# A change to a kernel

A Trainium2 kernel in raw Bass. Each change is traced through the code before it is run; then its result is given, and at the end why.

## The inputs

The reference program's inputs, by name, type and shape:

~~~text
x: float32 [50000, 128]
src: int32 [25000]
dst: int32 [25000]
edge_type_9: int32 [25000]
edge_weight1: float32 [25000, 1]
L0_gnn_W: float32 [128, 256]
L1_gnn_bn0_gamma: float32 [128]
L1_gnn_bn0_beta: float32 [128]
L1_gnn_W1: float32 [128, 128]
L1_gnn_b1: float32 [128]
L1_gnn_bn1_gamma: float32 [128]
L1_gnn_bn1_beta: float32 [128]
L1_gnn_W2: float32 [128, 128]
L1_gnn_b2: float32 [128]
L1_gnn_bn2_gamma: float32 [128]
L1_gnn_bn2_beta: float32 [128]
L2_gnn_W: float32 [128, 128]
L2_gnn_b: float32 [128]
L3_gnn_W_msg: float32 [128, 128]
L3_gnn_b_msg: float32 [128]
L3_gnn_edge_embed: float32 [9, 128]
L3_gnn_W_ih: float32 [384, 128]
L3_gnn_W_hh: float32 [384, 128]
L3_gnn_b_ih: float32 [384]
L3_gnn_b_hh: float32 [384]
~~~

## The kernel

This version passes the check below. Parts that the changes do not touch are left out, as marked.

~~~python
import numpy as np
import concourse.bass as bass
from concourse import mybir
N_NODES, N_EDGES, F = 50000, 25000, 128
P = 128
STEPS = 49
NT = 8
ET = 4
NODE_TILES, EDGE_TILES = STEPS * NT, STEPS * ET
NPAD, EPAD = NODE_TILES * P, EDGE_TILES * P
W1C = F + 4
NTYPES = 9
# ... lines 13 to 19 stand in the diff
class Stage:
    def __init__(self, nc, name, per):
        self.sem = nc.alloc_semaphore(name)
        self.per = per
    def before(self, phase):
        return sum(STEPS * self.per.get(p, 0) for p in PHASES[:PHASES.index(phase)])
    def at(self, phase, step, k=None):
        per = self.per[phase]
        return step * per + (self.before(phase) + (per if k is None else k))
    def end(self, phase):
        return self.before(phase) + STEPS * self.per.get(phase, 0)
class Slots:
    def __init__(self, nc, name, per, n):
        own = [nc.alloc_semaphore(f"{name}{s}") for s in range(n)]
        self.sems = own * (4 // n)
# ... lines 35 to 37 left out
    def at(self, phase, q, s, back=0):
        q, s = q + (s - back) // 4 if (s - back) // 4 else q, (s - back) % 4
        per = 16 * self.per[phase]
        return q * (per * (4 // self.n)) + (self.before(phase, s) + per * (s // self.n + 1))
    def end(self, phase, s):
        return self.before(phase, s) + 16 * self.per.get(phase, 0) * len(range(s % self.n, STEPS, self.n))
def steps(eng, *stages):
    longest = max(lag for lag, _ in stages)
    first = (4 + longest + 3) // 4
    def turn(t):
        for lag, body in stages:
            if 0 <= t - lag < STEPS:
                body(t - lag, (t - lag) // 4, (t - lag) % 4)
    for t in range(4 * first):
        turn(t)
    with eng.Fori(first, STEPS // 4) as group:
        for i in range(4):
            for lag, body in stages:
                back = (i - lag) // 4
                body(group * 4 + (i - lag), group + back if back else group, (i - lag) % 4)
    for t in range(STEPS - 1, STEPS + longest):
        turn(t)
def early(step, n):
    return isinstance(step, int) and step < n
def build(nc, x, gidx_d, dst_d, nxt_d, typ_d, wgt_d, dstrow_d, WaT, WbT, W1, W2, WL2T, WmT, WihT, WhhT,
# ... lines 63 to 66 left out
    add, sub, mul, mx, eq = ALU.add, ALU.subtract, ALU.mult, ALU.max, ALU.is_equal
    def sb(name, shape, dt=f32):
        return nc.alloc_sbuf_tensor(name, shape, dt)
# ... lines 70 to 80 left out
    iota_lo, iota_hi = sb("iota_lo", [P, P]), sb("iota_hi", [P, NODE_TILES])
# ... lines 82 to 84 left out
    emb_sb, bmsg_sb = sb("emb_sb", [NTYPES, F]), sb("bmsg_sb", [NTYPES, F])
# ... lines 86 to 93 left out
    hi_f, lo_f = sb("hi_f", [P, EDGE_TILES]), sb("lo_f", [P, EDGE_TILES])
# ... lines 95 to 97 left out
    drow = [sb(f"drow{s}", [P, 1 + ET * P], i32) for s in range(4)]
# ... lines 99 to 108 left out
    def four(name, shape, n, dt=f32):
        return [sb(f"{name}{s}", shape, dt) for s in range(n)] * (4 // n)
# ... lines 111 to 114 left out
    nstd, nrs, nbias = sb("nstd", [P, NT]), four("nrs", [P, NT], 2), four("nbias", [P, NT], 2)
    zb = four("z", [P, NT, F], 4)
    zT = four("zT", [P, NT * F], 2)
    yout = four("yout", [P, NT, W1C], 4)
    hbuf = four("hbuf", [P, NT, F + 1], 2)
    aT = four("aT", [P, NT * F], 2)
    rn = [sb(f"rn{g}", [P, 4 * P]) for g in range(2)]
    hmn = [sb(f"hmn{g}", [P, 4 * P]) for g in range(2)]
    upd = four("upd", [P, 2, 4 * P], 2)
    grow, srow = four("grow", [P, ET], 4, u32), four("srow", [P, ET], 2, u32)
    msg = [b[:, 0:ET, :] for b in zb]
    sel = [b[:, ET:2 * ET, :] for b in zb]
    msgw = [b[:, 0:ET, :] for b in yout]
# ... lines 128 to 142 stand in the diff
    tp_ps, y_ps, gram_ps = bank[0:2], bank[2:4], bank[7]
    deg_ps = bank[6]
    zT_ps, aT_ps, back_ps = bank[0], bank[2], [bank[3], bank[1]]
    r_ps, hn_ps, in_ps, u_ps = bank[4:8]
    D = DENSE
    loaded = Slots(nc, "loaded", {p: 1 for p in ["E0"] + D}, 4)
    agg_in = Slots(nc, "agg_in", {p: 1 for p in D}, 4)
    stored = Slots(nc, "stored", {p: 1 for p in D}, 4)
    gathered = Slots(nc, "gathered", {p: ET for p in EDGE}, 4)
    scattered = Slots(nc, "scattered", {p: ET for p in EDGE}, 2)
    drow_in = Slots(nc, "drow_in", {p: 1 for p in EDGE}, 4)
    idx_ok, srow_ok = (Stage(nc, n, {p: 1 for p in EDGE}) for n in ("idx_ok", "srow_ok"))
    cols_ok = Stage(nc, "cols_ok", {p: 3 for p in EDGE})
    estats = Stage(nc, "estats", {p: ET for p in LN_EDGE})
    emoments = Stage(nc, "emoments", {p: ET for p in LN_EDGE})
    ers_ok = Stage(nc, "ers_ok", {p: 1 for p in LN_EDGE})
    eww_ok = Stage(nc, "eww_ok", {p: 1 for p in EDGE})
    centred = Stage(nc, "centred", {p: ET for p in LN_EDGE})
    scaled = Stage(nc, "scaled", {"E1": ET, "E2": 1, "E4": ET})
# ... lines 162 to 177 stand in the diff
               "A3": ((MEAN, mean), (RSTD, rstd), (AGG, sqd), (SELF, dinv2)),
               "A5": ((AGG, sqd), (SELF, dinv2)), "A6": ((RSTD, rstd), (BIAS, mbias)),
               "A7": (), "A8": ((RSTD, rstd), (BIAS, mbias))}
    ncols_ok = Stage(nc, "ncols_ok", {p: len(COLUMNS[p]) for p in D})
    z_ok = Stage(nc, "z_ok", {p: NT for p in ("A1", "A3", "A6", "A8")})
    agg_ok = Stage(nc, "agg_ok", {"A1": NT, "A3": NT, "A5": NT, "A6": 2, "A7": 1})
    tp_done = Stage(nc, "tp_done", {"A1": 2, "A3": 2, "A5": 2, "A8": 4})
    zT_raw = Stage(nc, "zT_raw", {"A3": 2})
    zT_ok = Stage(nc, "zT_ok", {"A1": 2, "A3": 2, "A5": 2, "A8": 4})
    y_done = Stage(nc, "y_done", {"A1": 2, "A3": 2, "A5": 2, "A8": NT})
    y_raw = Stage(nc, "y_raw", {"A3": NT, "A5": NT, "A6": 2})
    y_ok = Stage(nc, "y_ok", {"A1": 2, "A3": 1, "A5": 1, "A6": 1, "A7": 1, "A8": 2})
    gelu_ok = Stage(nc, "gelu_ok", {"A7": 1})
# ... lines 191 to 193 left out
    nstd_ok = Stage(nc, "nstd_ok", {"A1": 1})
    nrs_ok = Stage(nc, "nrs_ok", {"A1": 1})
    nbias_ok = Stage(nc, "nbias_ok", {"A1": 1})
    h_ok = Stage(nc, "h_ok", {"A1": NT})
    gram_done = Stage(nc, "gram_done", {"A1": 1, "A3": 1, "A5": 1})
    gate_ok = Stage(nc, "gate_ok", {"A8": 4})
    hn_ok = Stage(nc, "hn_ok", {"A8": 2})
    nin_ok = Stage(nc, "nin_ok", {"A8": 2})
    tanh_ok = Stage(nc, "tanh_ok", {"A8": 2})
    hmn_ok = Stage(nc, "hmn_ok", {"A8": 2})
    zhn_ok = Stage(nc, "zhn_ok", {"A8": 2})
    nzh_ok = Stage(nc, "nzh_ok", {"A8": 2})
    back_done = Stage(nc, "back_done", {"A8": 2})
# ... lines 207 to 214 stand in the diff
    READY = 1
    W_DMAS, E_DMAS = 8 + 2 + 1 + 3, 6
    MOM_OF = {"E0": 0, "A6": 1, "A7": 2}
    WEIGHT_LAG = {"E0": 3, "E1": 3, "E2": 3, "E3": 4, "E4": 4}
    COEF_OF = {"A1": 0, "A3": 1, "A5": 2}
    SRC = {"E0": x, "E1": x1_d, "E2": t1_d, "E3": x2_d, "E4": x3_d}
    XIN = {"A1": x, "A3": x1_d, "A5": t1_d, "A6": x1_d, "A7": x2_d, "A8": x3_d}
    DIN = {"A1": agg_d, "A3": agg_d, "A5": agg_d, "A6": t2_d, "A7": agg_d, "A8": agg_d}
    OUT = {"A1": x1_d, "A3": t1_d, "A5": t2_d, "A6": x2_d, "A7": x3_d, "A8": out}
    EW = {"E0": wb, "E1": w1, "E2": w2, "E3": wl2}
    NW = {"A1": wa, "A3": w1, "A5": w2}
    def held(eng, semaphore, value):
# ... lines 227 to 233 stand in the diff
        for s in range(landed.n):
            held(eng, landed.sems[s], landed.end(last, s))
        if last in COEF_OF:
            held(eng, coef_ready, COEF_OF[last] + 1)
    with nc.Block() as block:
        @block.sync
        def _(sp):
            for a, b in ((gidx, gidx_d), (dst_i, dst_d), (nxt_i, nxt_d), (typ_i, typ_d), (wgt, wgt_d)):
                sp.dma_start(a[:], b).then_inc(edges_in, 16)
            sp.dma_start(vec[:], vecs).then_inc(edges_in, 16)
            for a, b in ((wa, WaT), (wb, WbT), (w1, W1), (w2, W2), (wl2, WL2T), (wm, WmT), (wih, WihT), (whh, WhhT)):
                sp.dma_start(a[:], b).then_inc(weights_in, 16)
            sp.dma_start(emb_sb[:], emb).then_inc(weights_in, 16)
            sp.dma_start(bmsg_sb[:], rows[3:4, :].to_broadcast([NTYPES, F])).then_inc(weights_in, 16)
            sp.dma_start(gb[:], gate_biases).then_inc(weights_in, 16)
            for i in range(3):
                sp.dma_start(row[:, i, :], rows[i:i + 1, :].to_broadcast([P, F])).then_inc(weights_in, 16)
            def transfers(ph):
# ... lines 252 to 254 left out
                def load(c, q, s):
                    if not early(c, 4):
                        if ph == "E0":
                            held(sp, nstats.sem, nstats.at(ph, c - 4))
                        else:
                            held(sp, y_ok.sem, y_ok.at(ph, c - 4))
                    sp.dma_start(xin[s][:], src[c]).then_inc(loaded.sems[s], 16)
                    if ph != "E0":
# ... lines 263 to 268 stand in the diff
                def store(c, q, s):
                    held(sp, y_ok.sem, y_ok.at(ph, c))
                    width = W1C if ph == "A1" else F
                    sp.dma_start(ov[c], yout[s][:, :, 0:width]).then_inc(stored.sems[s], 16)
                if ph == "E0":
                    steps(sp, (0, destinations), (1, load))
                elif ph in EDGE:
                    steps(sp, (0, destinations))
                elif ph == "A8":
# ... lines 278 to 284 stand in the diff
                sp.wait_ge(stored.sems[s], stored.end("A8", s))
        @block.gpsimd
        def _(pool):
            nc.gpsimd.memset(ident[:], 0.0).then_inc(consts, 1)
            nc.gpsimd.memset(ones[:], 1.0).then_inc(consts, 1)
            nc.gpsimd.iota(iota_lo[:], [[1, P]], base=0, channel_multiplier=0,
                           allow_small_or_imprecise_dtypes=True).then_inc(consts, 1)
            nc.gpsimd.iota(iota_hi[:], [[1, NODE_TILES]], base=0, channel_multiplier=0,
# ... lines 293 to 299 left out
            def edge(ph):
                table = SRC[ph]
                def gather(c, q, s):
                    if not early(c, 4):
                        held(pool, gathered.sems[s], gathered.at(ph, q, s, 4))
                        held(pool, seg_done.sem, seg_done.at(ph, c - 4))
                    nc.gpsimd.tensor_copy(grow[s][:], gidx[:, bass.ds(c * ET, ET)]).then_inc(idx_ok.sem, 1)
                    held(pool, idx_ok.sem, idx_ok.at(ph, c))
                    for k in range(ET):
                        to = msgw[s][:, k, :] if ph == "E1" else msg[s][:, k, :]
                        pool.indirect_dma_start(
                            out=to, out_offset=None, in_=table,
                            in_offset=bass.IndirectOffsetOnAxis(ap=grow[s][:, k:k + 1], axis=0),
                        ).then_inc(gathered.sems[s], 16)
                def scatter(c, q, s):
                    if not early(c, 2):
                        held(pool, scattered.sems[s], scattered.at(ph, q, s, 2))
                    nc.gpsimd.tensor_copy(srow[s][:], scat[:, bass.ds(c * ET, ET)]).then_inc(srow_ok.sem, 1)
                    held(pool, srow_ok.sem, srow_ok.at(ph, c))
                    held(pool, res_ok.sem, res_ok.at(ph, c))
                    for k in range(ET):
                        src = res[s][:, k, :]
                        pool.indirect_dma_start(
                            out=agg_d, out_offset=bass.IndirectOffsetOnAxis(ap=srow[s][:, k:k + 1], axis=0),
# ... lines 324 to 332 stand in the diff
                elif ph == "A6":
                    def body(c, q, s):
                        held(pool, agg_in.sems[s], agg_in.at("A6", q, s))
                        nc.gpsimd.tensor_tensor(din[s][:], din[s][:], a_row[2][:, None, :].to_broadcast([P, NT, F]),
                                                mul).then_inc(agg_ok.sem, 1)
                        held(pool, agg_ok.sem, agg_ok.at("A6", c, 1))
                        nc.gpsimd.tensor_tensor(din[s][:], din[s][:], c_row[2][:, None, :].to_broadcast([P, NT, F]),
                                                add).then_inc(agg_ok.sem, 1)
                    steps(pool, (0, body))
        @block.scalar
        def _(act):
# ... lines 344 to 350 left out
            def edge(ph):
                def std(c, q, s):
                    act.wait_ge(emoments.sem, emoments.at(ph, c))
                    root(estd[:], emv[:, :, 1]).then_inc(estd_ok.sem, 1)
                def middle(c, q, s):
                    if ph == "E3":
                        act.wait_ge(seg_ok.sem, seg_ok.at(ph, c))
                        if not early(c, 2):
                            act.wait_ge(out_done.sem, out_done.at(ph, c - 2))
                        nc.scalar.activation(act_in[s], segT[s], ACT.Gelu_apprx_tanh).then_inc(act_ok.sem, 1)
                    else:
                        act.wait_ge(seg_done.sem, seg_done.at(ph, c))
                        if not early(c, 2):
                            act.wait_ge(msg_done.sem, msg_done.at(ph, c - 1))
                        nc.scalar.copy(act_in[s], seg_ps[s][:]).then_inc(act_ok.sem, 1)
                        nc.scalar.copy(cnt[:], cnt_ps[0:NTYPES, :]).then_inc(act_ok.sem, 1)
                def result(c, q, s):
                    if not early(c, 2):
                        act.wait_ge(scattered.sems[s], scattered.at(ph, q, s, 2))
# ... lines 370 to 380 stand in the diff
                    act.wait_ge(agg_in.sems[s], agg_in.at(ph, q, s))
                    act.wait_ge(ncols_ok.sem, ncols_ok.at(ph, c))
                    for k in range(NT):
                        nc.scalar.mul(din[s][:, k, :], din[s][:, k, :], ncol[s][:, 2, k:k + 1]).then_inc(agg_ok.sem, 1)
                def rows(c, q, s, tiles=range(NT)):
                    act.wait_ge(loaded.sems[s], loaded.at(ph, q, s))
                    act.wait_ge(ncols_ok.sem, ncols_ok.at(ph, c))
                    if not early(c, 4):
                        last = tp_done if ph == "A8" else y_ok
                        act.wait_ge(last.sem, last.at(ph, c - 4))
# ... lines 391 to 393 left out
                def transposed(c, q, s):
                    if not early(c, 2):
                        act.wait_ge(y_done.sem, y_done.at(ph, c - 2))
                    for g in range(2):
                        cols = slice(g * 4 * F, (g + 1) * 4 * F)
# ... lines 399 to 402 left out
                        else:
                            ready_to = zT_raw if ph == "A3" else zT_ok
                            nc.scalar.activation(zT[s][:, cols], tp_ps[g][:], ACT.Relu).then_inc(ready_to.sem, 1)
                    if ph == "A3":
                        for g in range(2):
                            cols = slice(g * 4 * F, (g + 1) * 4 * F)
# ... lines 409 to 416 left out
                def std(c, q, s):
# ... lines 418 to 426 left out
                def gates(c, q, s, g):
# ... lines 428 to 430 left out
                    nc.scalar.activation(rn[g][:], r_ps[:], ACT.Sigmoid, bias=gb[:, 0:1]).then_inc(gate_ok.sem, 1)
# ... lines 432 to 435 left out
                def new(c, q, s, g):
                    act.wait_ge(nin_ok.sem, nin_ok.at(ph, c, g + 1))
                    nc.scalar.activation(rn[g][:], rn[g][:], ACT.Tanh, bias=gb[:, 2:3]).then_inc(tanh_ok.sem, 1)
                def turned(c, q, s, g):
# ... lines 440 to 442 left out
                    cols = slice(g * 4 * P, (g + 1) * 4 * P)
                    act.wait_ge(tp_done.sem, tp_done.at(ph, c, 2 * g + 1))
                    nc.scalar.copy(zT[s][:, cols], zT_ps[:]).then_inc(zT_ok.sem, 1)
                    act.wait_ge(tp_done.sem, tp_done.at(ph, c, 2 * g + 2))
                    nc.scalar.copy(aT[s][:, cols], aT_ps[:]).then_inc(zT_ok.sem, 1)
# ... lines 448 to 451 left out
                if ph == "A1":
                    steps(act, (4, std), (1, scale), (2, transposed), (4, norm))
                elif ph in ("A3", "A5"):
                    steps(act, (1, scale), (2, transposed))
                elif ph == "A6":
                    steps(act, (1, rows))
                elif ph == "A7":
                    steps(act, (1, gelu))
                else:
# ... lines 461 to 467 stand in the diff
                    if ph == "E0":
                        act.wait_ge(degs, 2)
                        nc.scalar.activation(sqd[:], sqd[:], ACT.Sqrt).then_inc(degs, 1)
                else:
# ... lines 472 to 480 left out
        def _(pe):
            pe.wait_ge(consts, 7)
            pe.wait_ge(weights_in, 16 * W_DMAS)
            def edge(ph):
                def message(c, q, s):
                    pe.wait_ge(act_ok.sem, act_ok.at(ph, c))
                    if not early(c, 1):
                        pe.wait_ge(seg_ok.sem, seg_ok.at(ph, c - 1))
                    nc.tensor.matmul(msg_ps[:], wm[:], act_in[s], start=True, stop=False)
                    nc.tensor.matmul(msg_ps[:], emb_sb[:], cnt[:], start=False, stop=True).then_inc(msg_done.sem, 1)
                def sums(c, q, s):
                    start = early(c, 1)
                    pe.wait_ge(sel_ok.sem, sel_ok.at(ph, c))
                    if ph in ("E1", "E2"):
                        pe.wait_ge(msg_ok.sem, msg_ok.at(ph, c))
                    elif ph == "E4":
                        pe.wait_ge(scaled.sem, scaled.at(ph, c))
                        pe.wait_ge(onehot_ok.sem, onehot_ok.at(ph, c))
                        if not start:
                            pe.wait_ge(act_ok.sem, act_ok.at(ph, c - 1))
                    else:
                        pe.wait_ge(centred.sem, centred.at(ph, c))
                    if not early(c, 2):
                        if ph == "E4":
                            pe.wait_ge(act_ok.sem, act_ok.at(ph, c - 2))
                        else:
                            pe.wait_ge(seg_ok.sem, seg_ok.at(ph, c - 2))
                    if ph == "E4":
                        for k in range(ET):
                            nc.tensor.matmul(cnt_ps[0:NTYPES, k * P:(k + 1) * P], onehot[s][:, k, :], sel[s][:, k, :],
                                             start=True, stop=True)
                    for k in range(ET):
# ... lines 513 to 524 stand in the diff
                    else:
                        pe.wait_ge(seg_ok.sem, seg_ok.at(ph, c))
                    if not early(c, 2):
                        pe.wait_ge(res_ok.sem, res_ok.at(ph, c - 2))
                    src = (act_in if ph == "E3" else segT)[s]
                    for k in range(ET):
                        o, i = out_ps[s][:, k * F:(k + 1) * F], src[:, k * P:(k + 1) * P]
                        last = nc.tensor.transpose(o, i, ident[:]) if ph == "E4" else \
                            nc.tensor.matmul(o, i, EW[ph][:], start=True, stop=True)
                    last.then_inc(out_done.sem, 1)
                if ph == "E4":
                    steps(pe, (3, message), (4, weight), (1, sums))
                else:
                    steps(pe, (WEIGHT_LAG[ph], weight), (1, sums))
            def dense(ph):
                def transposes(c, q, s):
                    for g in range(2):
                        if ph == "A5":
                            pe.wait_ge(loaded.sems[s], loaded.at(ph, q, s))
                        else:
                            pe.wait_ge(z_ok.sem, z_ok.at(ph, c, 4 * g + 4))
                        if not early(c, 1):
                            pe.wait_ge((zT_raw if ph == "A3" else zT_ok).sem,
                                       (zT_raw if ph == "A3" else zT_ok).at(ph, c - 1, g + 1))
                        for k in range(4 * g, 4 * g + 4):
                            src = xin[s] if ph == "A5" else zb[s]
                            last = nc.tensor.transpose(tp_ps[g][:, k % 4 * P:(k % 4 + 1) * P], src[:, k, :], ident[:])
                        last.then_inc(tp_done.sem, 1)
                def products(c, q, s):
                    for g in range(2):
# ... lines 555 to 561 left out
                        for k in range(4 * g, 4 * g + 4):
                            o = y_ps[g][:, k % 4 * F:(k % 4 + 1) * F]
                            nc.tensor.matmul(o, zT[s][:, k * P:(k + 1) * P], NW[ph][:], start=True, stop=False)
                            last = nc.tensor.matmul(o, ident[:], din[s][:, k, :], start=False, stop=True)
                        last.then_inc(y_done.sem, 1)
                def turn(c, q, s, g):
                    for i, (ps, rows) in enumerate(((zT_ps, zb[s]), (aT_ps, din[s]))):
                        if i == 0:
                            pe.wait_ge(z_ok.sem, z_ok.at(ph, c, 4 * g + 4))
                        else:
                            pe.wait_ge(agg_in.sems[s], agg_in.at(ph, q, s))
# ... lines 573 to 576 left out
                        for k in range(4):
                            last = nc.tensor.transpose(ps[:, k * P:(k + 1) * P], rows[:, 4 * g + k, :], ident[:])
                        last.then_inc(tp_done.sem, 1)
                def gate_products(c, q, s, g):
                    pe.wait_ge(zT_ok.sem, zT_ok.at(ph, c, 2 * g + 2))
                    h, a = (b[s][:, g * 4 * P:(g + 1) * 4 * P] for b in (zT, aT))
                    for ps, parts, reader, k in (
# ... lines 584 to 590 left out
                        for j, (w, x_, i) in enumerate(parts):
                            last = nc.tensor.matmul(ps[:], w[:, i * F:(i + 1) * F], x_, start=j == 0,
                                                    stop=j == len(parts) - 1)
                        last.then_inc(y_done.sem, 1)
                def back(c, q, s, g):
# ... lines 596 to 598 left out
                    for k in range(4):
                        last = nc.tensor.transpose(back_ps[g][:, k * F:(k + 1) * F], upd[s][:, g, k * P:(k + 1) * P],
                                                   ident[:])
                    last.then_inc(back_done.sem, 1)
                def half(body, g):
                    return lambda c, q, s: body(c, q, s, g)
                def gram(c, q, s):
                    if ph == "A1":
# ... lines 607 to 609 left out
                    r = hbuf[s] if ph == "A1" else yout[s]
                    for k in range(NT):
                        last = nc.tensor.matmul(gram_ps[:, 0:F + 1], r[:, k, 0:F], r[:, k, 0:F + 1],
                                                start=early(c, 1) and k == 0, stop=False,
                                                skip_group_check=True)
                    last.then_inc(gram_done.sem, 1)
                if ph == "A8":
                    steps(pe, (3, half(gate_products, 0)), (4, half(back, 0)), (4, half(back, 1)), (2, half(turn, 0)),
                          (3, half(gate_products, 1)), (2, half(turn, 1)))
                elif ph == "A1":
# ... lines 620 to 626 stand in the diff
                elif ph in ("A1", "A3", "A5", "A8"):
                    dense(ph)
                if ph in COEF_OF:
                    pe.wait_ge(coef, 9 * COEF_OF[ph] + 9)
                    nc.tensor.matmul(bank[6][:, 0:F], ones[:], diag_a[:], start=True, stop=True)
                    nc.tensor.matmul(bank[6][:, F:2 * F], ones[:], diag_c[:], start=True, stop=True).then_inc(coef_rows, 1)
        @block.vector
        def _(dve):
# ... lines 635 to 662 left out
            def moments(ph, c, rows_of):
# ... lines 664 to 666 left out
                if not early(c, 1):
# ... lines 668 to 670 left out
            def keep(ph, c):
                held(dve, nmoments.sem, nmoments.at(ph, c))
                v.tensor_copy(mean[:, bass.ds(c * NT, NT)], nmv[:, :, 0]).then_inc(kept.sem, 1)
                v.tensor_copy(rstd[:, bass.ds(c * NT, NT)], nmv[:, :, 1]).then_inc(kept.sem, 1)
            def edge(ph):
# ... lines 676 to 689 stand in the diff
                        return
                    raw = msgw[s] if ph == "E1" else msg[s]
                    dve.wait_ge(gathered.sems[s], gathered.at(ph, q, s))
                    for k in range(ET):
                        v.bn_stats(est[:, k, :], raw[:, k, 0:F]).then_inc(estats.sem, 1)
# ... lines 695 to 697 left out
                def front(c, q, s):
                    m = msg[s]
                    raw = msgw[s] if ph == "E1" else m
                    if ph not in LN_EDGE:
                        dve.wait_ge(gathered.sems[s], gathered.at(ph, q, s))
                    else:
                        dve.wait_ge(emoments.sem, emoments.at(ph, c))
                        if ph == "E1" and not early(c, 4):
                            dve.wait_ge(seg_done.sem, seg_done.at(ph, c - 4))
                        for k in range(ET):
                            v.tensor_scalar(m[:, k, :], raw[:, k, 0:F], emv[:, k, 0:1], 0.0, sub, mx)\
                                .then_inc(centred.sem, 1)
                        dve.wait_ge(estd_ok.sem, estd_ok.at(ph, c))
# ... lines 711 to 716 stand in the diff
                        v.tensor_copy(eww[:], raw[:, :, F]).then_inc(eww_ok.sem, 1)
                        v.tensor_copy(dinv_src[:, bass.ds(c * ET, ET)], raw[:, :, F])
                    elif ph == "E2":
                        v.tensor_copy(eww[:], ecol[s][:, 1, :]).then_inc(eww_ok.sem, 1)
                    elif ph == "E3":
                        v.tensor_tensor(eww[:], ers[:], ecol[s][:, 1, :], mul).then_inc(eww_ok.sem, 1)
                    else:
                        v.memset(eww[:], 1.0).then_inc(eww_ok.sem, 1)
                    if ph == "E1":
                        dve.wait_ge(centred.sem, centred.at(ph, c))
                        for k in range(ET):
                            v.scalar_tensor_tensor(m[:, k, :], m[:, k, :], ers[:, k:k + 1], a_row[0][:], mul, mul)\
# ... lines 729 to 732 left out
                    elif ph == "E2":
# ... lines 734 to 736 left out
                        v.tensor_tensor(m, m, c_row[1][:, None, :].to_broadcast([P, ET, F]), add)\
                            .then_inc(msg_ok.sem, 1)
                    elif ph == "E4":
                        dve.wait_ge(centred.sem, centred.at(ph, c))
                        for k in range(ET):
                            v.tensor_scalar(m[:, k, :], m[:, k, :], ers[:, k:k + 1], None, mul).then_inc(scaled.sem, 1)
                        if not early(c, 2):
                            dve.wait_ge(seg_done.sem, seg_done.at(ph, c - 2))
                        for k in range(ET):
                            v.tensor_scalar(onehot[s][:, k, :], iota_lo[:, 0:NTYPES], ecol[s][:, 2, k:k + 1], None, eq)\
                                .then_inc(onehot_ok.sem, 1)
                    dve.wait_ge(eww_ok.sem, eww_ok.at(ph, c))
                    if not early(c, 4):
                        held(dve, seg_done.sem, seg_done.at(ph, c - 4))
# ... lines 751 to 767 stand in the diff
                        dve.wait_ge(msg_done.sem, msg_done.at(ph, c))
                        ps = msg_ps
# ... lines 770 to 776 stand in the diff
                        if k > 0:
                            carry = segT[s][:, k * P - 1:k * P]
                            held(dve, seg_ok.sem, seg_ok.at(ph, c, k))
                        elif start:
                            carry = zero_col[:]
# ... lines 782 to 791 stand in the diff
                        keep(ph, c - 1)
                    dve.wait_ge(loaded.sems[s], loaded.at(ph, q, s))
# ... lines 794 to 800 stand in the diff
                    keep(ph, STEPS - 1)
            def dense(ph):
                def columns(c, q, s):
                    if not early(c, 4):
                        last = z_ok if ph == "A8" else y_ok
                        held(dve, last.sem, last.at(ph, c - 4))
                    for i, a in COLUMNS[ph]:
                        v.tensor_copy(ncol[s][:, i, :], a[:, bass.ds(c * NT, NT)]).then_inc(ncols_ok.sem, 1)
                def front(c, q, s):
                    if ph in ("A1", "A3"):
                        held(dve, ncols_ok.sem, ncols_ok.at(ph, c))
                        dve.wait_ge(loaded.sems[s], loaded.at(ph, q, s))
                        if not early(c, 4):
                            held(dve, tp_done.sem, tp_done.at(ph, c - 4))
                        for k in range(NT):
                            v.tensor_scalar(zb[s][:, k, :], xin[s][:, k, :], ncol[s][:, 0, k:k + 1],
                                            ncol[s][:, 1, k:k + 1], sub, mul).then_inc(z_ok.sem, 1)
                    if ph == "A7":
                        dve.wait_ge(agg_in.sems[s], agg_in.at(ph, q, s))
                        v.tensor_tensor(din[s][:], din[s][:], row[:, 2:3, :].to_broadcast([P, NT, F]), add)\
                            .then_inc(agg_ok.sem, 1)
                def back(c, q, s):
                    X, Dn, Y, z = xin[s], din[s], yout[s], zb[s]
                    if not early(c, 4):
                        held(dve, stored.sems[s], stored.at(ph, q, s, 4))
# ... lines 826 to 829 left out
                    if ph == "A1":
                        v.tensor_copy(Y[:, :, F:W1C], ncol[s][:, 3, :, None].to_broadcast([P, NT, 4]))
                        for g in range(2):
                            ks = slice(4 * g, 4 * g + 4)
                            dve.wait_ge(y_done.sem, y_done.at(ph, c, g + 1))
                            v.scalar_tensor_tensor(Y[:, ks, 0:F], y_ps[g][:].rearrange("p (k f) -> p k f", f=F), 0.0,
                                                   X[:, ks, :], mx, add).then_inc(y_ok.sem, 1)
                    if ph in ("A3", "A5"):
                        for k in range(NT):
                            dve.wait_ge(y_done.sem, y_done.at(ph, c, k // 4 + 1))
                            v.scalar_tensor_tensor(Y[:, k, 0:F], y_ps[k // 4][:, k % 4 * F:(k % 4 + 1) * F],
                                                   ncol[s][:, 3, k:k + 1], row[:, 0 if ph == "A3" else 1, :],
                                                   mul, add).then_inc(y_raw.sem, 1)
# ... lines 843 to 849 left out
                    if ph == "A6":
# ... lines 851 to 854 left out
                        v.tensor_tensor(z[:], z[:], X[:], add).then_inc(y_raw.sem, 1)
                        dve.wait_ge(y_raw.sem, y_raw.at(ph, c, 2))
                        dve.wait_ge(agg_ok.sem, agg_ok.at(ph, c))
                        v.tensor_tensor(Y[:, :, 0:F], z[:], Dn[:], add).then_inc(y_ok.sem, 1)
                    if ph == "A7":
                        dve.wait_ge(gelu_ok.sem, gelu_ok.at(ph, c))
                        v.tensor_tensor(Y[:, :, 0:F], z[:], X[:], add).then_inc(y_ok.sem, 1)
# ... lines 862 to 864 left out
                def candidate(c, q, s, g):
                    dve.wait_ge(gate_ok.sem, gate_ok.at(ph, c, 2 * g + 1))
                    dve.wait_ge(y_done.sem, y_done.at(ph, c, 4 * g + 2))
                    v.scalar_tensor_tensor(rn[g][:], hn_ps[:], gb[:, 5:6], rn[g][:], add, mul).then_inc(hn_ok.sem, 1)
                    dve.wait_ge(hn_ok.sem, hn_ok.at(ph, c, g + 1))
                    dve.wait_ge(y_done.sem, y_done.at(ph, c, 4 * g + 3))
                    v.tensor_tensor(rn[g][:], rn[g][:], in_ps[:], add).then_inc(nin_ok.sem, 1)
                def mix(c, q, s, g):
# ... lines 873 to 877 left out
                    v.tensor_tensor(u, d, u, mul).then_inc(zhn_ok.sem, 1)
                    dve.wait_ge(zhn_ok.sem, zhn_ok.at(ph, c, g + 1))
                    v.tensor_tensor(u, u, n, add).then_inc(nzh_ok.sem, 1)
                def new_rows(c, q, s, g):
                    if not early(c, 4):
                        held(dve, stored.sems[s], stored.at(ph, q, s, 4))
                    ks = slice(4 * g, 4 * g + 4)
                    dve.wait_ge(back_done.sem, back_done.at(ph, c, g + 1))
                    v.tensor_tensor(yout[s][:, ks, 0:F], back_ps[g][:].rearrange("p (k f) -> p k f", f=F),
                                    xin[s][:, ks, :], add).then_inc(y_ok.sem, 1)
                def half(body, g):
                    return lambda c, q, s: body(c, q, s, g)
                def tail(c, q, s):
# ... lines 891 to 902 left out
                    v.tensor_copy(rstd[:, bass.ds(c * NT, NT)], nrs[s][:]).then_inc(kept.sem, 1)
                    v.tensor_copy(mbias[:, bass.ds(c * NT, NT)], nbias[s][:]).then_inc(kept.sem, 1)
                later = 2 if ph in ("A6", "A7") else 3
                stages = [(0, columns), (1, front)]
# ... lines 907 to 909 left out
                if ph == "A8":
                    stages = [(3, half(candidate, 0)), (4, half(mix, 1)), (4, half(new_rows, 0)), (4, half(new_rows, 1)),
                              (3, half(mix, 0)), (3, half(candidate, 1)), (0, columns)]
                steps(dve, *stages)
            def roots(ph):
                i = MOM_OF[ph]
                held(dve, kept.sem, kept.end(ph))
# ... lines 917 to 920 left out
                v.scalar_tensor_tensor(mbias[:], mean[:], -1.0, rstd[:], mul, mul).then_inc(mom, 1)
                dve.wait_ge(mom, 3 * i + 3)
            def coefficients(ph):
# ... lines 924 to 929 left out
                dve.wait_ge(gram_done.sem, gram_done.end(ph))
# ... lines 931 to 937 left out
                one(v.tensor_tensor(a_col[i][:], bn_col[:, 5:6], vec[:, 2 * i:2 * i + 1], mul))
                one(v.scalar_tensor_tensor(c_col[i][:], a_col[i][:], bn_col[:, 0:1], vec[:, 2 * i + 1:2 * i + 2], mul, sub))
                v.tensor_scalar(diag_a[:], ident[:], a_col[i][:], None, mul)
                v.tensor_scalar(diag_c[:], ident[:], c_col[i][:], -1.0, mul, mul).then_inc(coef, 1)
                k[0] += 1
                dve.wait_ge(coef, k[0])
                v.tensor_scalar(c_col[i][:], c_col[i][:], -1.0, None, mul)
                dve.wait_ge(coef_rows, i + 1)
                v.tensor_copy(a_row[i][:], bank[6][:, 0:F]).then_inc(coef_end, 1)
                v.tensor_copy(c_row[i][:], bank[6][:, F:2 * F]).then_inc(coef_end, 1)
                dve.wait_ge(coef_end, 2 * i + 2)
                if i == 2:
# ... lines 950 to 961 stand in the diff
                        dve.wait_ge(degs, 3)
                        v.tensor_scalar(rdeg[:], deg[:], 1.0, None, mx).then_inc(degs, 1)
                        dve.wait_ge(degs, 4)
                        v.reciprocal(rdeg[:], rdeg[:]).then_inc(degs, 1)
                        v.reciprocal(dinv[:], sqd[:]).then_inc(degs, 1)
                        v.tensor_scalar(dinv2[:], deg[:], 1.0, None, add).then_inc(degs, 1)
# ... lines 968 to 971 left out
                else:
                    gate(dve, ph)
                    if ph in ("A3", "A5"):
# ... lines 975 to 980 left out
                    if ph in COEF_OF:
                        if ph == "A1":
                            for s in range(4):
                                held(dve, stored.sems[s], stored.end("A1", s))
                        coefficients(ph)
_OUT = "out_dram"
def kernel(**inputs):
# ... lines 988 to 998 left out
    drow = np.full((1, 1 + EPAD), DST_NONE, dst.dtype)
    drow[0, 0] = DST_NONE + 1
# ... lines 1001 to 1020 left out
    args = [nc.dram_tensor(f"in_{n}", a.shape, mybir.dt.from_np(a.dtype), kind="ExternalInput").ap()
            for n, a in arrays.items()]
    args.append(nc.dram_tensor(_OUT, (NPAD, F), mybir.dt.float32, kind="ExternalOutput").ap())
# ... lines 1024 to 1026 left out
~~~

## The check

Each version is built for the chip and then run in the instruction-level simulator with its race detector on. The run must end, and the outputs must be finite and agree with the reference within bounds. A version can fail by a data race, a semaphore race, a deadlock, NaN or inf, wrong values, a read of memory that it has not written, or a refusal by the build. The simulator fills memory that was never written with NaN and refuses most reads of bytes that still belong to an earlier tile.

## Change 1, to the kernel above

~~~diff
--- before.py
+++ after.py
@@ -13,7 +13,7 @@
 EPS = 1e-5
 DST_NONE = 60000
 LAST_ROWS = N_NODES - (NODE_TILES - 2) * P
-PHASES = ["E0", "A1", "E1", "A3", "E2", "A5", "A6", "E3", "A7", "E4", "A8"]
+PHASES = ["D0", "E0", "A1", "E1", "A3", "E2", "A5", "A6", "E3", "A7", "E4", "A8"]
 EDGE = ["E0", "E1", "E2", "E3", "E4"]
 LN_EDGE = ["E0", "E1", "E3", "E4"]
 DENSE = ["A1", "A3", "A5", "A6", "A7", "A8"]
@@ -128,15 +128,14 @@
     segT = [b[:, 0:ET * P] for b in zT]
     act_in = [b[:, ET * P:2 * ET * P] for b in zT]
     ecol = four("ecol", [P, 3, ET], 4)
-    lastcol = four("lastcol", [P, ET], 4)
     est, emv = sb("est", [P, ET, 6]), sb("emv", [P, ET, 2])
     estd, ers, eww = sb("estd", [P, ET]), sb("ers", [P, ET]), sb("eww", [P, ET])
     onehot = four("onehot", [P, ET, NTYPES], 2)
-    cmask = sb("cmask", [P, P])
+    first = [hmn[0], hmn[1]] * 2
     cnt = sb("cnt", [NTYPES, ET * P])
     res = four("res", [P, ET, F], 2)
-    oh_lo, oh_hi = sb("oh_lo", [P, ET, P], bf16), sb("oh_hi", [P, ET, NODE_TILES], bf16)
-    digit = sb("digit", [P, 2, ET])
+    oh_lo, oh_hi = four("oh_lo", [P, ET, P], 2, bf16), four("oh_hi", [P, ET, NODE_TILES], 2, bf16)
+    high, low = four("high", [P, ET], 2), four("low", [P, ET], 2)
     bank = [nc.alloc_psum_tensor(f"bank{i}", [P, 512], f32) for i in range(8)]
     seg_ps, out_ps = bank[0:2] * 2, bank[2:4] * 2
     cnt_ps, msg_ps = bank[4], bank[5]
@@ -162,16 +161,17 @@
     msg_ok = Stage(nc, "msg_ok", {"E1": 1, "E2": 1})
     sel_ok = Stage(nc, "sel_ok", {p: ET for p in EDGE})
     onehot_ok = Stage(nc, "onehot_ok", {"E4": ET})
-    mask_ok = Stage(nc, "mask_ok", {p: ET for p in EDGE})
+    mask_ok = Stage(nc, "mask_ok", {p: 1 for p in EDGE})
     seg_ok = Stage(nc, "seg_ok", {p: ET for p in EDGE})
     res_ok = Stage(nc, "res_ok", {p: 1 for p in EDGE})
-    oh_ok = Stage(nc, "oh_ok", {"E0": 2 * ET})
+    high_ok, low_ok = Stage(nc, "high_ok", {"D0": 1}), Stage(nc, "low_ok", {"D0": 1})
+    hi_ok, lo_ok = Stage(nc, "hi_ok", {"D0": ET}), Stage(nc, "lo_ok", {"D0": ET})
     estd_ok = Stage(nc, "estd_ok", {p: 1 for p in LN_EDGE})
     act_ok = Stage(nc, "act_ok", {"E3": 1, "E4": 2})
     seg_done = Stage(nc, "seg_done", {p: 1 for p in EDGE})
     msg_done = Stage(nc, "msg_done", {"E4": 1})
     out_done = Stage(nc, "out_done", {p: 1 for p in EDGE})
-    deg_done = Stage(nc, "deg_done", {"E0": 1})
+    deg_done = Stage(nc, "deg_done", {"D0": 1})
     ST = ["E0", "A1", "A6", "A7"]
     MEAN, RSTD, AGG, SELF, BIAS = range(5)
     COLUMNS = {"A1": ((MEAN, mean), (RSTD, rstd), (AGG, rdeg), (SELF, dinv)),
@@ -207,8 +207,6 @@
     mom, mom_std = sem("mom"), sem("mom_std")
     consts, weights_in, edges_in = sem("consts"), sem("weights_in"), sem("edges_in")
     filled, prep, ready, degs = sem("filled"), sem("prep"), sem("ready"), sem("degs")
-    digits_ok = Stage(nc, "digits_ok", {"E0": 2})
-    last_ok = Stage(nc, "last_ok", {p: 1 for p in EDGE})
     coef_end, ones_ok = sem("coef_end"), sem("ones_ok")
     coef, coef_std, coef_rows, coef_ready, passed = (sem("coef"), sem("coef_std"), sem("coef_rows"),
                                                      sem("coef_ready"), sem("passed"))
@@ -227,7 +225,7 @@
         eng.wait_ge(semaphore, value)
         eng.sem_inc(passed, 1)
     def gate(eng, phase):
-        if phase == "E0":
+        if PHASES.index(phase) <= 1:
             return
         last = PHASES[PHASES.index(phase) - 1]
         landed = scattered if last in EDGE else stored
@@ -263,6 +261,7 @@
                         sp.dma_start(din[s][:], other[c]).then_inc(agg_in.sems[s], 16)
                 def destinations(c, q, s):
                     if not early(c, 4):
+                        held(sp, sel_ok.sem, sel_ok.at(ph, c - 4))
                         held(sp, mask_ok.sem, mask_ok.at(ph, c - 4))
                     sp.dma_start(drow[s][:], dstrow_d[0:1, bass.ds(c * (ET * P), 1 + ET * P)].to_broadcast([P, 1 + ET * P]))\
                         .then_inc(drow_in.sems[s], 16)
@@ -278,7 +277,7 @@
                     steps(sp, (0, load), (4, store))
                 else:
                     steps(sp, (0, load), (3, store))
-            for ph in PHASES:
+            for ph in PHASES[1:]:
                 gate(sp, ph)
                 transfers(ph)
             for s in range(4):
@@ -324,9 +323,21 @@
                             in_=src, in_offset=None, bounds_check=NPAD - 1, oob_is_err=False,
                         ).then_inc(scattered.sems[s], 16)
                 steps(pool, (0, gather), (WEIGHT_LAG[ph] + 1, scatter))
+            def low_columns(c, q, s):
+                if not early(c, 2):
+                    held(pool, lo_ok.sem, lo_ok.at("D0", c - 2))
+                nc.gpsimd.tensor_copy(low[s][:], lo_f[:, bass.ds(c * ET, ET)]).then_inc(low_ok.sem, 1)
+            def low_digits(c, q, s):
+                held(pool, low_ok.sem, low_ok.at("D0", c))
+                if not early(c, 2):
+                    held(pool, deg_done.sem, deg_done.at("D0", c - 2))
+                for k in range(ET):
+                    nc.gpsimd.tensor_scalar(oh_lo[s][:, k, :], iota_lo[:], low[s][:, k:k + 1], None, eq)\
+                        .then_inc(lo_ok.sem, 1)
             held(pool, ready, READY)
+            steps(pool, (1, low_digits), (0, low_columns))
             held(pool, filled, 16 * STEPS)
-            for ph in PHASES:
+            for ph in PHASES[1:]:
                 gate(pool, ph)
                 if ph in EDGE:
                     edge(ph)
@@ -370,11 +381,11 @@
                     act.wait_ge(out_done.sem, out_done.at(ph, c))
                     nc.scalar.copy(res[s][:].rearrange("p k f -> p (k f)"), out_ps[s][:]).then_inc(res_ok.sem, 1)
                 stages = []
-                if ph in LN_EDGE:
-                    stages.append((0, std))
                 if ph in ("E3", "E4"):
                     stages.append((3 if ph == "E3" else 2, middle))
                 stages.append((WEIGHT_LAG[ph], result))
+                if ph in LN_EDGE:
+                    stages.append((0, std))
                 steps(act, *stages)
             def dense(ph):
                 def scale(c, q, s):
@@ -461,7 +472,7 @@
                     steps(act, (3, half(gates, 0)), (1, rows_half(0)), (3, half(new, 0)), (2, half(turned, 0)),
                           (3, half(gates, 1)), (1, rows_half(1)), (3, half(new, 1)), (2, half(turned, 1)))
             act.wait_ge(weights_in, 16 * W_DMAS)
-            for ph in PHASES:
+            for ph in PHASES[1:]:
                 gate(act, ph)
                 if ph in EDGE:
                     edge(ph)
@@ -513,12 +524,6 @@
                         last = nc.tensor.matmul(seg_ps[s][:, k * P:(k + 1) * P], msg[s][:, k, :], sel[s][:, k, :],
                                                 start=True, stop=True)
                     last.then_inc(seg_done.sem, 1)
-                    if ph == "E0":
-                        pe.wait_ge(oh_ok.sem, oh_ok.at(ph, c))
-                        for k in range(ET):
-                            last = nc.tensor.matmul(deg_ps[:, 0:NODE_TILES], oh_lo[:, k, :], oh_hi[:, k, :],
-                                                    start=start and k == 0, stop=False, skip_group_check=True)
-                        last.then_inc(deg_done.sem, 1)
                 def weight(c, q, s):
                     if ph == "E3":
                         pe.wait_ge(act_ok.sem, act_ok.at(ph, c))
@@ -620,7 +625,15 @@
                     steps(pe, (3, products), (2, transposes), (5, gram))
                 else:
                     steps(pe, (3, products), (2, transposes), (4, gram))
-            for ph in PHASES:
+            def degrees(c, q, s):
+                pe.wait_ge(lo_ok.sem, lo_ok.at("D0", c))
+                pe.wait_ge(hi_ok.sem, hi_ok.at("D0", c))
+                for k in range(ET):
+                    last = nc.tensor.matmul(deg_ps[:, 0:NODE_TILES], oh_lo[s][:, k, :], oh_hi[s][:, k, :],
+                                            start=early(c, 1) and k == 0, stop=False, skip_group_check=True)
+                last.then_inc(deg_done.sem, 1)
+            steps(pe, (0, degrees))
+            for ph in PHASES[1:]:
                 gate(pe, ph)
                 if ph in EDGE:
                     edge(ph)
@@ -676,14 +689,10 @@
                 def columns(c, q, s):
                     if not early(c, 4):
                         held(dve, sel_ok.sem, sel_ok.at(ph, c - 4))
-                        held(dve, mask_ok.sem, mask_ok.at(ph, c - 4))
                     v.tensor_copy(ecol[s][:, 0, :], dst_f[:, bass.ds(c * ET, ET)]).then_inc(cols_ok.sem, 1)
                     v.tensor_copy(ecol[s][:, 1, :], (dinv_src if ph == "E2" else wgt)[:, bass.ds(c * ET, ET)])\
                         .then_inc(cols_ok.sem, 1)
                     v.tensor_copy(ecol[s][:, 2, :], typ_f[:, bass.ds(c * ET, ET)]).then_inc(cols_ok.sem, 1)
-                    held(dve, drow_in.sems[s], drow_in.at(ph, q, s))
-                    v.tensor_copy(lastcol[s][:], drow[s][:, 0:ET * P].rearrange("p (k q) -> p k q", q=P)[:, :, 0])\
-                        .then_inc(last_ok.sem, 1)
                 def statistics(c, q, s):
                     columns(c, q, s)
                     if ph not in LN_EDGE:
@@ -711,6 +720,7 @@
                         v.reciprocal(ers[:], estd[:]).then_inc(ers_ok.sem, 1)
                         dve.wait_ge(ers_ok.sem, ers_ok.at(ph, c))
                     held(dve, cols_ok.sem, cols_ok.at(ph, c))
+                    held(dve, drow_in.sems[s], drow_in.at(ph, q, s))
                     if ph == "E0":
                         v.tensor_copy(eww[:], ers[:]).then_inc(eww_ok.sem, 1)
                     elif ph == "E1":
@@ -751,17 +761,12 @@
                     for k in range(ET):
                         v.tensor_scalar(sel[s][:, k, :], drow[s][:, k * P + 1:k * P + 1 + P],
                                         ecol[s][:, 0, k:k + 1], eww[:, k:k + 1], eq, mul).then_inc(sel_ok.sem, 1)
-                def digits(c, q, s):
-                    if not early(c, 1):
-                        held(dve, deg_done.sem, deg_done.at(ph, c - 1))
-                    v.tensor_copy(digit[:, 0, :], hi_f[:, bass.ds(c * ET, ET)]).then_inc(digits_ok.sem, 1)
-                    v.tensor_copy(digit[:, 1, :], lo_f[:, bass.ds(c * ET, ET)]).then_inc(digits_ok.sem, 1)
-                    held(dve, digits_ok.sem, digits_ok.at(ph, c))
-                    for k in range(ET):
-                        v.tensor_scalar(oh_hi[:, k, :], iota_hi[:], digit[:, 0, k:k + 1], None, eq)\
-                            .then_inc(oh_ok.sem, 1)
-                        v.tensor_scalar(oh_lo[:, k, :], iota_lo[:], digit[:, 1, k:k + 1], None, eq)\
-                            .then_inc(oh_ok.sem, 1)
+                    if not early(c, 2):
+                        held(dve, seg_ok.sem, seg_ok.at(ph, c - 2))
+                    v.tensor_tensor(first[s][:].rearrange("p (k q) -> p k q", q=P),
+                                    drow[s][:, 1:1 + ET * P].rearrange("p (k q) -> p k q", q=P),
+                                    drow[s][:, 0:ET * P].rearrange("p (k q) -> p k q", q=P)[:, :, 0:1]
+                                    .to_broadcast([P, ET, P]), eq).then_inc(mask_ok.sem, 1)
                 def totals(c, q, s):
                     start = early(c, 1)
                     if ph == "E4":
@@ -770,7 +775,7 @@
                     else:
                         dve.wait_ge(seg_done.sem, seg_done.at(ph, c))
                         ps = seg_ps[s]
-                    held(dve, last_ok.sem, last_ok.at(ph, c))
+                    held(dve, mask_ok.sem, mask_ok.at(ph, c))
                     if not early(c, 2):
                         held(dve, out_done.sem, out_done.at(ph, c - 2))
                     for k in range(ET):
@@ -782,10 +787,8 @@
                         else:
                             carry = segT[(s + 3) % 4][:, ET * P - 1:ET * P]
                             held(dve, seg_ok.sem, seg_ok.at(ph, c - 1))
-                        v.tensor_scalar(cmask[:], drow[s][:, k * P + 1:k * P + 1 + P],
-                                        lastcol[s][:, k:k + 1], carry, eq, mul).then_inc(mask_ok.sem, 1)
-                        dve.wait_ge(mask_ok.sem, mask_ok.at(ph, c, k + 1))
-                        v.tensor_tensor(segT[s][:, k * P:(k + 1) * P], ps[:, k * P:(k + 1) * P], cmask[:], add)\
+                        cols = slice(k * P, (k + 1) * P)
+                        v.scalar_tensor_tensor(segT[s][:, cols], first[s][:, cols], carry, ps[:, cols], mul, add)\
                             .then_inc(seg_ok.sem, 1)
                 def input_moments(c, q, s):
                     if not early(c, 1):
@@ -794,7 +797,7 @@
                     moments(ph, c, lambda k: xin[s][:, k, :])
                 stages = [(1, front), (3 if ph == "E4" else 2, totals)]
                 if ph == "E0":
-                    stages += [(1, digits), (1, input_moments)]
+                    stages.append((1, input_moments))
                 stages.append((0, statistics))
                 steps(dve, *stages)
                 if ph == "E0":
@@ -950,12 +953,24 @@
                     v.tensor_tensor(c_row[2][:], c_row[2][:], c_row[0][:], add).then_inc(coef_end, 1)
                     dve.wait_ge(coef_end, 7)
                 dve.sem_inc(coef_ready, 1)
-            for ph in PHASES:
+            def high_columns(c, q, s):
+                if not early(c, 2):
+                    held(dve, hi_ok.sem, hi_ok.at("D0", c - 2))
+                v.tensor_copy(high[s][:], hi_f[:, bass.ds(c * ET, ET)]).then_inc(high_ok.sem, 1)
+            def high_digits(c, q, s):
+                held(dve, high_ok.sem, high_ok.at("D0", c))
+                if not early(c, 2):
+                    held(dve, deg_done.sem, deg_done.at("D0", c - 2))
+                for k in range(ET):
+                    v.tensor_scalar(oh_hi[s][:, k, :], iota_hi[:], high[s][:, k:k + 1], None, eq)\
+                        .then_inc(hi_ok.sem, 1)
+            steps(dve, (1, high_digits), (0, high_columns))
+            for ph in PHASES[1:]:
                 if ph in EDGE:
                     gate(dve, ph)
                     edge(ph)
                     if ph == "E0":
-                        dve.wait_ge(deg_done.sem, deg_done.end("E0"))
+                        dve.wait_ge(deg_done.sem, deg_done.end("D0"))
                         v.tensor_copy(deg[:], deg_ps[:, 0:NODE_TILES]).then_inc(degs, 1)
                         dve.wait_ge(degs, 1)
                         v.tensor_scalar(sqd[:], deg[:], 1.0, None, add).then_inc(degs, 1)
~~~

### Trace

1. Hunks in order.
- `PHASES` gains "D0" at index 0.
- `lastcol`, `cmask` and `digit` go. `first` aliases `hmn[0]`/`hmn[1]`. `oh_lo`, `oh_hi`, `high` and `low` get two buffers each.
- `mask_ok` drops to 1 per step. `oh_ok`, `digits_ok` and `last_ok` go. `high_ok`, `low_ok`, `hi_ok` and `lo_ok` arrive, and `deg_done` moves to D0.
- `gate` returns for indices 0 and 1.
- SP `destinations` adds a `sel_ok` wait for c-4. The phase loops use `PHASES[1:]`.
- Pool gains `low_columns` and `low_digits`.
- ACT puts `std` last in its turn.
- PE moves the degree matmuls to `degrees` on bank 6, before E0.
- DVE `columns` loses the `mask_ok` wait and the lastcol copy. `front` gains the `drow_in` wait and the write of `first`. `totals` waits on `mask_ok` and uses one fused instruction. `high_columns` and `high_digits` are new, and the degree read waits on the end of D0.

2. Counts. `before("D0")` is 0, so `deg_done.end("D0")` = 49, and `degrees` increments once per step over 49 steps. Stages without D0 add `per.get` = 0 for it, so their E0 values are unchanged. `gate("E0")` has index 1 and returns, so no wait on a previous D0 transfer is formed. A1 still looks at E0. The counts agree.

3. D0 on DVE.
- Turn 0 is `high_columns(0)`. Turn 1 is `high_digits(0)`, `high_columns(1)`. Turn 2 is `high_digits(1)`, then `high_columns(2)` with `hi_ok` >= 4, from `high_digits(0)`, already issued.
- Turn 3 is `high_digits(2)`, which waits `deg_done` >= 1 from PE `degrees(0)`. That needs `lo_ok` >= 4 and `hi_ok` >= 4, both available.
- Middle c=20 waits `deg_done` >= 19, and last c=48 waits >= 47. All are met by earlier work.

Pool has the same shape. Are two buffers enough for PE's reads? Buffer c%2 is rewritten only after `deg_done` of c-2, so they are.

4. D0 operands. Pool reads SBUF only (`iota_lo`, `low`) and writes bf16 in SBUF, so PSUM is not touched from Pool. Counts of 0/1 are exact in bf16. `lo_f` on Pool is read behind `held(pool, ready, READY)`; the increment of `ready` and the writes of `hi_f`/`lo_f` are in lines left out. The PE start flag is set only for c=0, k=0. The E0 matmuls go to banks 0 to 3, so nothing clears bank 6's bits before `deg` is copied. The Trainium skill's PSUM page scopes a start's clearing to one bank, which closes that.

5. Space. Added per partition: `oh_lo` 1024 B, `oh_hi` 4*392*2 = 3136 B, and `high`/`low` 64 B. Removed: `cmask` 512, `lastcol` 64, `digit` 32. The net is about 3.5 KiB, and the total cannot be formed from the printed lines.

6. The `drow` ring. Who reads `drow[s]`? Only `front(c)`, in the `sel` writes and the `first` write. `destinations(c)` waits for both `sel_ok` and `mask_ok` of c-4, so the reload is ordered. The `drow_in` wait precedes both reads. `ecol` is rewritten behind `sel_ok` c-4. It closes.

7. ACT order. Can `std` at the end starve DVE? In E0, ACT turn c runs `result(c-3)` and then `std(c)`. `result(c-3)` needs PE `weight(c-3)` in PE turn c, which needs `seg_ok(c-3)` from DVE turn c-1. DVE needs `std(c)` only in turn c+1. In E3, `middle(c-3)` needs `seg_ok(c-3)`, also DVE turn c-1. No cycle comes from the reorder. `estd` is overwritten by `std(c)` only after `emoments(c)`, which DVE issues after reading `estd` in `front(c-1)`.

8. The fused `totals`. `scalar_tensor_tensor` takes `first` in SBUF, a [P,1] carry in SBUF and `ps[:, cols]` in PSUM: one PSUM tensor, which is legal. It computes eq * carry + ps, the same as the old mask and add. The carry's wait on `seg_ok` stands just above it. `hmn` is otherwise an A8 buffer, and A8 starts after the E4 scatters, which depend on all `totals`.

9. The `first` ring has two buffers, and `front(c)` now contains:
`if not early(c, 2): held(dve, seg_ok.sem, seg_ok.at(ph, c - 2))`.
Is that increment always issued earlier on DVE? The stages are `[(1, front), (3 if ph == "E4" else 2, totals)]`. For lag 2 (E0 to E3), `front(c)` is in turn c+1 and `totals(c-2)` in turn c. With c=2, the wait is in turn 3 and `totals(0)` in turn 2. With c=20, turn 21 against turn 20. With c=48, turn 49 against turn 48. Those phases pass the wait.

10. E4 uses lag 3. `totals(c-2)` then runs in turn (c-2)+3 = c+1, the same turn as `front(c)`, and `turn` walks the list in order with `front` first. For E4, `steps` has longest = 3 and first = 2, so turns 0 to 7 are unrolled:
- turn 1: `front(0)`, no wait, `statistics(1)`
- turn 2: `front(1)`, early, `statistics(2)`
- turn 3: `front(2)`, then `totals(0)`, then `statistics(3)`

`front(2)` waits `seg_ok` >= before(E4) + 4. `before(E4)` = 4 * 49 * 4 = 784, so it needs 788. Only `totals(0)` of E4 raises `seg_ok` past 784, and it stands behind the wait in the DVE stream.

11. Could anything else raise `seg_ok`? Its printed increments are all in `totals` on DVE. The Trainium skill's PSUM page calls the VectorE queue strict FIFO, so the later instructions cannot overtake. DVE stops for good. PE `message(1)` (needing `seg_ok(0)`), ACT and Pool then run dry behind it.

12. Was there a comparable wait before? The old E4 `front` waited on `seg_done` c-2 and c-4, which PE produces. `sums(0)` needs `sel_ok(0)` from DVE turn 1, so those pass. The old `cmask` was made inside `totals` itself. The new ring of depth two is one step short for a distance of two turns between `front` and `totals`.

13. Weighing. No printed line shows a race or an illegal operand in D0 or in phases E0 to A7. The self-wait in E4, turn 3, holds on every schedule: DVE waits for 788 while its own increments to 788 follow. The forecast is a hang in phase E4.

Verdict before the run: it deadlocks (chance of passing: 3 in 100).

### Result

The version failed with a data race.

~~~text
RaceCondition: Single-core race (core 0)
WRITE(cnt) without proper synchronization with prior op READ(cnt) which is PE instruction #6492, but this WRITE is only synchronized with PE instructions through #6490.
Prior Instruction I-11120 :  PE Matmult out=[dt.float32@bank5_set:[[512, 128], [1, 512]]] in=[dt.float32@cnt_set:[[512, 9], [1, 512]], dt.float32@emb_sb_set:[[128, 9], [1, 128]]] start_tensor_calc=False stop_tensor_calc=True tile_size=(32, 128) tile_position=(0, 0)  update:S[msg_done]++1
Current Instruction I-7041 : ACT TensorCopy out=[dt.float32@cnt_set:[[512, 9], [1, 512]]] in=[dt.float32@bank4_set:[[512, 9], [1, 512]]]  update:S[act_ok]++1
~~~

## Trying a fix

The message sets an ACT write of `cnt`, I-7041 in E4's `middle`, against the PE read I-11120, PE #6492, `message`'s second matmul; the write is ordered only through PE #6490. That fits `middle(1)`: its wait on `seg_done` reaches `sums(1)`, and PE issues `message(0)`'s two matmuls next. `early(c, 2)` skips the `msg_done` wait at c=1, although `cnt` has one buffer. Formerly `std(3)` preceded `middle(1)` in turn 3 and waited for DVE `statistics(3)`, which follows `totals(0)` and its `msg_done` wait. Moving `std` last removed that order, which step 7 missed. This repair waits from c=1, hence `early(c, 1)`. Steps 9 to 11's hang, at 788, remains behind this; placing `totals` before `front` in E4 supplies the count without more buffers.

~~~diff
--- before.py
+++ after.py
@@ -372,5 +372,5 @@
                     else:
                         act.wait_ge(seg_done.sem, seg_done.at(ph, c))
-                        if not early(c, 2):
+                        if not early(c, 1):
                             act.wait_ge(msg_done.sem, msg_done.at(ph, c - 1))
                         nc.scalar.copy(act_in[s], seg_ps[s][:]).then_inc(act_ok.sem, 1)
@@ -796,5 +796,5 @@
                     dve.wait_ge(loaded.sems[s], loaded.at(ph, q, s))
                     moments(ph, c, lambda k: xin[s][:, k, :])
-                stages = [(1, front), (3 if ph == "E4" else 2, totals)]
+                stages = [(3, totals), (1, front)] if ph == "E4" else [(1, front), (2, totals)]
                 if ph == "E0":
                     stages.append((1, input_moments))
~~~

`middle(1)` now waits for `message(0)`, which PE issues in turn 3 after `act_ok(0)`, so no cycle forms. In DVE turn 3 of E4, `totals(0)` raises `seg_ok` to 788 before `front(2)` waits for it; `totals(0)` itself needs `msg_done(0)`, which depends only on `front(0)` and `front(1)`. The remaining risk is E4's later steps and A8, which the first run never reached, such as the alias of `first` on `hmn`. A pass is likely. Chance of passing: 83 in 100.

The patched version passed the check.

The run confirms that the two hunks together suffice under the check; the patched version was not run on a chip. Neither hunk was tried alone, so the hang is not proven by a run. The patch cures the race and gives up the overlap of `middle(1)` with `message(0)`. "depends only on `front(0)` and `front(1)`" leaves out ACT's `middle(0)`. That `statistics` raises `emoments` rests on left-out lines.

## Why change 1 failed

A buffer's rewrite must be ordered after its last read; `cnt` has one buffer, and `std` standing first had met the rule for c=1 through its wait on `emoments`, without an explicit wait in `middle(1)` on `msg_done`. The Trainium skill's architecture page calls unsynced access by independent engines a real hazard, so on a chip `message(0)` could multiply `emb_sb` by step 1's counts. For the hang: an engine must not wait for an increment that stands later in its own queue.

The trace in hindsight. Step 7 fell short by an omission; what it says of cycles and of `estd` holds. It asked whether `std` last could starve DVE, found "No cycle comes from the reorder", and checked only the rewrite of `estd`. It never asked which ordering `std` first had supplied, and never ran `middle` in E4. Listing ACT turn 3 as `middle(1)`, `std(3)` against PE's `message(0)` would have shown the gap. Step 13's "No printed line shows a race" covered only D0 and phases to A7, leaving E4 unexamined for races.

The hang of steps 10 and 11 stands on recount, though no run reported it: the race needs only work of DVE turn 2, and the blocked wait is in turn 3. The patched version lacks it, since in E4 `totals(c-2)` now precedes `front(c)` within the turn.

To carry over. When a stage is moved within an engine's turn, list the waits it made before its old successors and check each access, above all each rewrite of a shared buffer, that relied on them, especially at the first steps where `early` drops the explicit wait.
